# A change to a kernel

A Trainium2 kernel in raw Bass. Each change is traced through the code before it is run; then its result is given, and at the end why.

## The inputs

From the reference program:

~~~python
kernel_name = 'mk_gnn_ffn_d1_gnn_r8_753b46'
~~~

The reference program's inputs, by name, type and shape:

~~~text
x: float32 [6250, 256]
src: int32 [200000]
dst: int32 [200000]
L0_gnn_W_l: float32 [256, 256]
L0_gnn_b_l: float32 [256]
L0_gnn_W_r: float32 [256, 256]
L0_gnn_ln_gamma: float32 [256]
L0_gnn_ln_beta: float32 [256]
L0_ffn_gate_w: float32 [256, 8]
L0_ffn_gate_b: float32 [8]
L0_ffn_w1: float32 [8, 256, 1024]
L0_ffn_b1: float32 [8, 1024]
L0_ffn_w2: float32 [8, 1024, 256]
L0_ffn_b2: float32 [8, 256]
~~~

## The kernel

This version passes the check below. Parts that the changes do not touch are left out, as marked.

~~~python
import math
from contextlib import ExitStack
import concourse.bass as bass
from concourse import mybir
F32 = mybir.dt.float32
I32 = mybir.dt.int32
F16 = mybir.dt.float16
ALU = mybir.AluOpType
ACT = mybir.ActivationFunctionType
AX = mybir.AxisListType
P = 128
N, D = 6250, 256
E = 200000
X, F = 8, 1024
CAP = -(-5 * N // (4 * X))
EPS = 1e-5
NT = -(-N // P)
# ... lines 18 to 20 left out
ROW = D + 4
PROB, TOKEN, RSTD, NMR = D, D + 1, D + 2, D + 3
NOBODY = 1 << 20
G = 8
# ... lines 25 to 31 left out
RSQRT_GUESS = 0x5F3759DF
SCALE = 4096.0
COUNT_SCALE = 16.0
# ... lines 35 to 46 stand in the diff
    m = expected(lo, hi)
    return math.ceil((m + 4 * math.sqrt(m)) / P)
GROUP_CHUNKS = [[chunks_for(t * P + q * GD, t * P + (q + 1) * GD) for q in range(TG)] for t in range(T)]
TILE_CHUNKS = [sum(c) for c in GROUP_CHUNKS]
TILE_COL = [sum(TILE_CHUNKS[:t]) for t in range(T + 1)]
COUNT_COLS = TILE_COL[T]
GATHER_CHUNKS = [chunks_for(t * P, (t + 1) * P) for t in range(T, NT)]
GATHER_COL = [sum(GATHER_CHUNKS[:u]) for u in range(NT - T + 1)]
GATHER_COLS = GATHER_COL[NT - T]
CAPS = [c for tile in GROUP_CHUNKS for c in tile] + GATHER_CHUNKS
# ... lines 57 to 66 stand in the diff
SLOTS = 6
ONEHOTS = 3
BLOCKS = -(-GATHER_COLS // COLS)
COUNT_BANKS = 4
TILE_OF = [u for u, c in enumerate(GATHER_CHUNKS) for _ in range(c)]
ROW_EDGES = 200
EDGE_ROWS = E // ROW_EDGES
EP = 125
EN = E // EP
# ... lines 76 to 86 stand in the diff
        dense = range(0)
        if t:
            turn, turns = mine.index(k) - 1, len(mine) - 1
            dense = range(NT * turn // turns, NT * (turn + 1) // turns) if turn >= 0 else range(0)
        at += n * chunk + len(dense) * source
# ... lines 92 to 101 left out
    while j < BLOCKS:
        out.append((None, T - 1, range(0), [j]))
        j += 1
    return out
STEPS = steps()
DENSE_DONE = {t: s for s, (_, t, dense, _) in enumerate(STEPS) if NT - 1 in dense}
# ... lines 108 to 114 stand in the diff
TAKE_DENSE, TAKE_TILE = {}, {}
for t_, s_ in DENSE_DONE.items():
    TAKE_DENSE.setdefault(min(max(s_ + 2, KEEP_STEP), len(STEPS) - 1), []).append(t_)
for u_, s_ in enumerate(TILE_DONE):
    later = TILE_FIRST[u_ + 2] if u_ + 2 < NT - T else len(STEPS) - 1
    take = min(max(s_ + 2, KEEP_STEP), later)
    assert take >= KEEP_STEP
# ... lines 122 to 129 stand in the diff
OPEN_BATCHES = [sum(batch_end(i) is None for i in range(k + 1)) for k in range(len(BATCHES))]
OPEN_BLOCKS = [sum(block_end(i) is None for i in range(j + 1)) for j in range(BLOCKS)]
class Own:
    def __init__(self, eng, sem):
        self.eng, self.sem, self.n, self.off, self.per = eng, sem, 0, None, None
    def __call__(self, ins):
        ins.then_inc(self.sem, 1)
        self.n += 1
        return ins
    def wait(self):
        self.eng.wait_ge(self.sem, self.n if self.off is None else self.off + self.n)
# ... lines 141 to 148 left out
def groups(eng, body, own=None, per=0):
# ... lines 150 to 157 left out
def staggered(eng, ahead, body, own=None, per=0):
# ... lines 159 to 172 left out
class Range:
# ... lines 174 to 176 left out
    def load(self, row):
        self.eng.load(self.regs, row)
        lo, hi = self.regs
        return (self.eng.snap(lo, min_val=0, max_val=NT - 1),
                self.eng.snap(hi, min_val=1, max_val=NT))
def gnn_moe(nc, x, src, dst, w_l, b_l, w_r, gamma, beta, gate_w, gate_b, w1, b1, w2, b2, out):
    ctx = ExitStack()
    with ctx:
        def sb(name, shape, dt=F32):
            return ctx.enter_context(nc.sbuf_tensor(name, shape, dt))
        def ps(name, shape):
            return ctx.enter_context(nc.psum_tensor(name, shape, F32))
        def sem(name):
            return ctx.enter_context(nc.semaphore(name))
        xn_table = nc.dram_tensor("xn_table", (N, 2 * D), F16).ap()
        slot_table = nc.dram_tensor("slot_table", (X * CAP, ROW), F32).ap()
# ... lines 193 to 198 stand in the diff
        rows_flat = sb("rows", [P, NT * ROW])
        rows = rows_flat[:, :].rearrange("p (t d) -> p t d", t=NT)
        counts = rows_flat[:, 0:NT * P].bitcast(F16).rearrange("p (b h d) -> p b h d", b=2, h=NT)
        hot = rows_flat[:, NT * P:NT * P + HOT_BATCHES * BATCH * HOT // 2].bitcast(F16).rearrange(
            "p (s w) -> p s w", w=HOT)
        assert NT * P + HOT_BATCHES * BATCH * HOT // 2 <= NT * ROW
# ... lines 205 to 207 left out
        sums_flat = sb("sums", [P, (NT + 1) * CNT])
# ... lines 209 to 213 left out
        assert (2 * G + 2 * HALF) * D <= SLOTS * COLS * GROW // 2
        stage_flat = sb("stage", [P, 2 * G * ROW])
        stage = stage_flat[:, :].rearrange("p (b g d) -> p b g d", b=2, g=G)
        o = 0
        codes = stage_flat[:, o:o + COUNT_COLS].bitcast(I32)
# ... lines 219 to 242 stand in the diff
        ranges = sb("ranges", [EP, EN // ROW_EDGES, 2], I32)
        again = sb("again", [1, 1], I32)
        lanes_now = sb("lanes_now", [P, len(LARGE)])
        over_sb = sb("over", [P, 4])
# ... lines 247 to 272 left out
        var = sb("var", [P, G])
        rs2 = sb("rs", [P, 2, G])
        nt_ = sb("nt_", [P, G])
        nmr2 = sb("nmr", [P, 2, G])
        rs, nmr = rs2[:, 0, :], nmr2[:, 0, :]
# ... lines 278 to 286 stand in the diff
        o = 4 * EN
        firsts_wide = sums_flat[:, o:o + EDGE_ROWS]
# ... lines 289 to 305 stand in the diff
                "p (t e) -> p t e", e=X)
        picked, score, descend, before, place = (route(k) for k in range(5))
        notfirst = route(5).rearrange("p t e -> p (t e)").rearrange("p (e t) -> p e t", e=X)
        slot_ix = sb("slot_ix", [P, NT], I32)
        token_ix = sb("token_ix", [P, NT], I32)
# ... lines 311 to 333 left out
        pC = [pH[0], pH[1], pT[0], pT[1]]
        pD, pB, pA = pR[0], pR[1], [pS, pG]
        x_in = [sem(f"x_in{g}") for g in range(len(GROUPS))]
# ... lines 337 to 344 stand in the diff
        norm_found, xn_ready, high_ready, pieces_ready, xs_ready, xn_stored, transposed0, xT_sb0, r_ps0, r_sb0 = (
            sem(s) for s in ("norm_found", "xn_ready", "high_ready", "pieces_ready", "xs_ready", "xn_stored", "transposed0",
                             "xT_sb0", "r_ps0", "r_sb0"))
# ... lines 348 to 354 stand in the diff
        gathered = [sem(f"gathered{s}") for s in range(SLOTS)]
        onehot_ready, block_summed, gather_summed, gather_taken, sums_cleared = (sem(s) for s in (
            "onehot_ready", "block_summed", "gather_summed", "gather_taken", "sums_cleared"))
        over_found, over_ps, again_ready = sem("over_found"), sem("over_ps"), sem("again_ready")
        fb_in, fb_gathered, fb_hot_ready, fb_summed, fb_taken, fb_done, general_over = (sem(s) for s in (
            "fb_in", "fb_gathered", "fb_hot_ready", "fb_summed", "fb_taken", "fb_done", "general_over"))
        w_l_in, back, group_back = sem("w_l_in"), sem("back"), sem("group_back")
        sums_ready, mean_ready, xT_ps2, xT_sb2, f_ps, g_sb, x1_ready, x1_stored, x2_ready, gT_ps, gT_sb, gate_ps, gate_sb = (
            sem(s) for s in ("sums_ready", "mean_ready", "xT_ps2", "xT_sb2", "f_ps", "g_sb", "x1_ready", "x1_stored",
                             "x2_ready", "gT_ps", "gT_sb", "gate_ps", "gate_sb"))
        shifted, exped, picked_ready, counts_ps, slots_ready, dispatched = (sem(s) for s in (
            "shifted", "exped", "picked_ready", "counts_ps", "slots_ready", "dispatched"))
        weights_in = [sem(f"weights_in{b}") for b in range(2)]
        rows_in = [sem(f"rows_in{b}") for b in range(2)]
        in_normed, inT_ps, inT_sb, hid_ps, hid_sb, y_ps, y_taken, y_ready = (sem(s) for s in (
            "in_normed", "inT_ps", "inT_sb", "hid_ps", "hid_sb", "y_ps", "y_taken", "y_ready"))
        b1_set = sem("b1_set")
        scattered = [sem(f"scattered{b}") for b in range(2)]
        scatter_claimed, final_free = sem("scatter_claimed"), sem("final_free")
# ... lines 374 to 379 left out
        def block_free(eng, j):
            u = block_end(j)
            if u is None:
                eng.wait_ge(block_summed, OPEN_BLOCKS[j])
# ... lines 384 to 390 stand in the diff
            edges = dst.rearrange("(p n) -> p n", p=EP)
            sp.dma_start(dst_i.bitcast(I32), edges).then_inc(dst_in, 16)
            sp.dma_start(src_i.bitcast(I32), src.rearrange("(p n) -> p n", p=EP)).then_inc(src_in, 16)
            def load_x(g):
# ... lines 395 to 400 stand in the diff
            sp.wait_ge(firsts_made, 1)
# ... lines 402 to 407 stand in the diff
            sp.wait_ge(codes_made, 1)
            sp.dma_start(code_table.rearrange("(p n) -> p n", p=EP), code_i.bitcast(I32)).then_inc(code_stored, 16)
            for g in range(4, 6):
                load_x(g)
            sp.wait_ge(tail_cleared, 1)
# ... lines 413 to 430 stand in the diff
                c, at = GATHER_CHUNKS[u], GATHER_COL[u]
                first = sp.snap(start[0], min_val=0, max_val=E - P * c)
                for ix, of in ((src_ix, src), (dst_ix, dst)):
                    sp.dma_start(ix[:, at:at + c], of[bass.ds(first, P * c)].rearrange("(p c) -> p c", p=P)
                                 ).then_inc(gather_ix_in[k], 16)
            def store_xn(g):
                t0, nt = GROUPS[g]
                sp.wait_ge(pieces_ready, t0 + nt)
                if nt == G:
                    sp.dma_start(xn_table[t0 * P:(t0 + G) * P, :].rearrange("(t p) d -> p t d", p=P),
                                 pieces[:, t0:t0 + G, 0:2 * D]).then_inc(xn_stored, 16)
# ... lines 442 to 444 left out
            for g, (t0, nt) in enumerate(GROUPS):
# ... lines 446 to 449 left out
                for b, h0 in enumerate(range(0, nt, HALF)):
                    n = min(HALF, nt - h0)
                    sp.wait_ge(res_biased, t0 + h0 + n)
# ... lines 453 to 468 stand in the diff
                         fill[:, :].unsqueeze(1).to_broadcast([P, full, ROW])).then_inc(table_filled, 16)
            sp.dma_start(slot_table[full * P:X * CAP, :], fill[0:X * CAP - full * P, :]).then_inc(table_filled, 16)
            sp.wait_ge(ranges_stored, 16)
            sp.wait_ge(again_ready, 1)
            rows_again = sp.value_load(again[0:1, 0:1], min_val=1, max_val=EDGE_ROWS)
# ... lines 474 to 479 left out
            sp.wait_ge(tile_summed, T)
            def load_back(t0, nt, b, g):
                at = bass.ds(t0, nt) if nt > 1 else slice(t0, t0 + 1)
                sp.dma_start(resid[:, at, :], res_table[:, at, :]).then_inc(back, 16)
                sp.dma_start(rows[:, at, 0:D], rows_table[:, at, :]).then_inc(back, 16)
# ... lines 485 to 487 left out
            def store_x1(t0, nt, b, g):
                sp.wait_ge(x1_ready, g + 1)
                if nt == G:
                    sp.dma_start(out[bass.ds(t0 * P, G * P), :].rearrange("(t p) d -> p t d", p=P),
                                 rows[:, bass.ds(t0, G), 0:D]).then_inc(x1_stored, 16)
# ... lines 493 to 500 left out
            def load_rows(e, b):
                first = e * CAP
# ... lines 503 to 506 left out
                sp.dma_start(slot_rows[b][0:TOK_LAST, TOK_TILES - 1, :],
                             slot_table[bass.ds(first + full, TOK_LAST), :]).then_inc(rows_in[b], 16)
# ... lines 509 to 522 left out
        @block.gpsimd
        def _(pool):
# ... lines 525 to 537 stand in the diff
            nc.gpsimd.affine_select(out=ident[:, :], in_=ident[:, :], compare_op=ALU.not_equal, fill=1.0, base=0,
# ... lines 539 to 551 stand in the diff
                           allow_small_or_imprecise_dtypes=True).then_inc(pool_consts, 1)
            nc.gpsimd.iota(key16[:, :].rearrange("p (h d) -> p h d", d=GD), [[1, NT], [NT, GD]], base=0,
                           channel_multiplier=0, allow_small_or_imprecise_dtypes=True).then_inc(pool_consts, 1)
            nc.gpsimd.iota(tile_base[:, :], [[P, NT]], base=0, channel_multiplier=0,
                           allow_small_or_imprecise_dtypes=True).then_inc(pool_consts, 1)
            nc.gpsimd.iota(token_ix[:, :], [[P, NT]], base=0, channel_multiplier=1).then_inc(pool_consts, 1)
            for k, pattern in enumerate(PATTERNS):
                at, q = PATTERN_COL[k], 0
                while q < TG:
                    c = pattern[q]
                    n = next((m for m in range(q, TG) if pattern[m] != c), TG) - q
                    own(nc.gpsimd.iota(bases[:, at:at + n * c].rearrange("p (n c) -> p n c", c=c), [[NT, n], [0, c]],
                                       base=NT * q, channel_multiplier=0, allow_small_or_imprecise_dtypes=True))
                    at, q = at + n * c, q + n
# ... lines 566 to 569 left out
            nc.gpsimd.memset(fill[:, TOKEN:TOKEN + 1].bitcast(I32), NOBODY).then_inc(fill_ready, 1)
# ... lines 571 to 633 left out
        def _(pe):
            def transpose_rows(at, of, n, ready, at_rows=P):
                for k in range(DK):
                    last = nc.tensor.transpose(at[:, k * P:k * P + n], of[0:n, k * P:(k + 1) * P], ident[0:n, 0:n])
                return last.then_inc(ready, 1)
            pe.wait_ge(pool_consts, POOL_CONSTS)
# ... lines 640 to 642 left out
            for g, (t0, nt) in enumerate(GROUPS):
                for j in range(nt + 1):
# ... lines 645 to 648 left out
                    if j > 0:
# ... lines 650 to 652 left out
                        for k in range(DK):
                            done = nc.tensor.matmul(pR[c][:, 0:D], xT[:, c, k * P:(k + 1) * P], w_r_sb[:, k, :],
                                                    start=(k == 0), stop=(k == DK - 1))
                        done.then_inc(r_ps0, 1)
            def count_batch(s):
                t, c0, n = BATCHES[s]
# ... lines 659 to 672 stand in the diff
            def sum_sources(t, sources):
# ... lines 674 to 680 stand in the diff
                    nc.tensor.matmul(pD[:, 0:CNT], of, pieces[:, h, D:D + CNT], start=first, stop=False)
                    done = nc.tensor.matmul(pD[:, 0:D], of, pieces[:, h, 0:D], start=False, stop=last)
                    if last:
                        done.then_inc(tile_summed, 1)
            def sum_block(j):
                pe.wait_ge(gathered[j % SLOTS], 16 * (GATHER_COLS - j * COLS if j == BLOCKS - 1 else COLS)
                           + 16 * COLS * (j // SLOTS))
                pe.wait_ge(onehot_ready, j + 1)
                for k in range(j * COLS, min((j + 1) * COLS, GATHER_COLS)):
                    u = TILE_OF[k]
                    first, last = k == GATHER_COL[u], k == GATHER_COL[u + 1] - 1
                    of, rows_in_slot = onehot[:, j % ONEHOTS, k % COLS, :], gath[:, (j % SLOTS) * COLS + k % COLS, :]
# ... lines 693 to 695 left out
                    done = nc.tensor.matmul(pA[u % 2][:, 0:D], of, rows_in_slot[:, 0:D], start=False, stop=last)
                    if last:
                        done.then_inc(gather_summed, 1)
                    elif k % COLS == COLS - 1:
                        done.then_inc(block_summed, 1)
            def general():
# ... lines 702 to 706 left out
                with pe.Fori(0, rows_again) as j:
# ... lines 708 to 710 left out
                    with pe.Fori(*tiles.load(fb_range)):
                        pe.reg_add(item, item, 1)
                        pe.wait_ge(fb_hot_ready, pe.snap(item))
                        for c in range(FB_COLS):
                            nc.tensor.matmul(pB[:, 0:CNT], fb_hot[:, c, :], fb_gath[:, c, D:D + CNT],
                                             start=(c == 0), stop=False)
                            last = nc.tensor.matmul(pB[:, 0:D], fb_hot[:, c, :], fb_gath[:, c, 0:D],
# ... lines 718 to 752 left out
            def gate2(t0, nt, b, g):
                for j in range(nt + 1):
# ... lines 755 to 758 left out
                    if j > 0:
# ... lines 760 to 762 left out
                        for k in range(DK):
                            last = nc.tensor.matmul(pG[:, (j - 1) * X:j * X], x2T[:, (j - 1) % 2, k * P:(k + 1) * P],
# ... lines 765 to 777 left out
            def two_experts(i, last):
                for b in range(2):
# ... lines 780 to 782 left out
                    for h, (c0, cn) in enumerate(HALVES):
                        for f in range(FK):
                            u = h * FK + f
                            pe.wait_ge(hid_sb, i * (4 * FK) + b * 2 * FK + u + 1)
                            for k in range(DK):
                                done = nc.tensor.matmul(pH[u % 2][:, 0:cn], w1_sb[b][:, k, f * P:(f + 1) * P],
                                                        inT[:, k, c0:c0 + cn], start=(k == 0), stop=(k == DK - 1))
                            done.then_inc(hid_ps, 1)
                    for m in range(TOK_TILES):
# ... lines 792 to 799 left out
                        for f in range(FK):
                            done = nc.tensor.matmul(pR[m % 2][0:n, 0:D], hidden[:, f, m * P:m * P + n],
# ... lines 802 to 809 left out
        def _(act):
# ... lines 811 to 846 left out
                        nc.scalar.copy(res_stage[:, (j - 1) // HALF, (j - 1) % HALF, :],
                                       pR[(j - 1) % 2][:, 0:D]).then_inc(r_sb0, 1)
# ... lines 849 to 859 stand in the diff
                    else:
# ... lines 861 to 867 stand in the diff
            nc.scalar.copy(sums_flat[:, :], fill[:, 0:1].to_broadcast([P, (NT + 1) * CNT])).then_inc(sums_cleared, 1)
            for t in range(T):
# ... lines 870 to 935 left out
        def _(dve):
# ... lines 937 to 993 left out
            nc.vector.tensor_scalar(ranges[:, :, 1], ranges[:, :, 1], 1.0, None, ALU.add).then_inc(ranges_found, 1)
            def stats(g):
# ... lines 996 to 999 left out
                nc.vector.engine_nop().then_inc(norm_found, 1)
            def add_xn(g):
# ... lines 1002 to 1004 left out
                nc.vector.tensor_tensor(v, v, xn_stage[:, g % 2, 0:nt, :], ALU.add).then_inc(xs_ready, 1)
                dve.wait_ge(high_ready, g + 1)
# ... lines 1007 to 1019 stand in the diff
            nc.vector.tensor_copy(row_ix[:, :], row_found[:, 1, :]).then_inc(rows_found, 1)
            stats(1)
            dve.wait_ge(row_edges_in, 16 * ROUNDS)
            below_rows = below[:, 0:ROUNDS * ROW_EDGES].rearrange("p (r n) -> p r n", r=ROUNDS)
            own(nc.vector.tensor_tensor(below_rows, row_edges[:, :, :],
                                        thresholds[:, :].unsqueeze(2).to_broadcast([P, ROUNDS, ROW_EDGES]), ALU.is_lt))
# ... lines 1026 to 1049 stand in the diff
                t, c0, _ = BATCHES[k]
                n, b = min(PART, TILE_CHUNKS[t] - c0), PARTS.index(k) % 2
# ... lines 1052 to 1059 stand in the diff
                own(nc.vector.tensor_copy(lane_dup[:, b, 0:n, :], lane_i.bitcast(I32).unsqueeze(2).to_broadcast([P, n, 4])))
                own(nc.vector.tensor_scalar(key_f, key_i.bitcast(I32), KEY_UNIT, -float(t * TG * NT), ALU.mult, ALU.add))
                own.wait()
                own(nc.vector.tensor_tensor(key_dup[:, b, 0:n, :], key_f.unsqueeze(2).to_broadcast([P, n, 4]),
                                            bases[:, base:base + n].unsqueeze(2).to_broadcast([P, n, 4]), ALU.subtract))
                own.wait()
            PARTS = [k for k, (_, c0, _) in enumerate(BATCHES) if c0 % PART == 0]
            def one_hots(k):
                t, c0, n = BATCHES[k]
# ... lines 1069 to 1071 left out
                at = (k % HOT_BATCHES) * BATCH
                if k >= HOT_BATCHES:
                    batch_free(dve, k - HOT_BATCHES)
                for v, like, of, w in ((hot[:, at:at + n, 0:P], lane16, lane_dup, P), (hot[:, at:at + n, P:HOT], key16, key_dup, GW)):
                    done = nc.vector.tensor_tensor(
# ... lines 1077 to 1079 left out
                done.then_inc(hots_ready, 1)
            def gather_hots(j):
# ... lines 1082 to 1084 left out
                while k0 < k1:
                    u = TILE_OF[k0]
                    c, n = k0 - GATHER_COL[u], min(k1, GATHER_COL[u + 1]) - k0
                    if c == 0:
                        dve.wait_ge(gather_ix_in[0 if u < 3 else 1], 16 * 2 * (3 if u < 3 else NT - T - 3))
# ... lines 1090 to 1095 left out
                    done = nc.vector.tensor_tensor(
                        onehot[:, j % ONEHOTS, k0 % COLS:k0 % COLS + n, :].rearrange("p n (a b) -> p n a b", b=4),
                        lane16[:, :].rearrange("p (a b) -> p a b", b=4).unsqueeze(1).to_broadcast([P, n, P // 4, 4]),
                        rel_dup[:, u % 2, c:c + n, :].unsqueeze(2).to_broadcast([P, n, P // 4, 4]), ALU.is_equal)
                    k0 += n
                done.then_inc(onehot_ready, 1)
# ... lines 1102 to 1108 stand in the diff
                nc.vector.tensor_reduce(over_sb[:, 0:1], over_sb[:, 1:4], AX.X, ALU.max).then_inc(over_found, 1)
            def find_keep():
                dve.wait_ge(over_ps, 1)
# ... lines 1112 to 1118 left out
                nc.vector.engine_nop().then_inc(again_ready, 1)
                dve.wait_ge(sums_cleared, 1)
            def take_dense(t):
                dve.wait_ge(tile_summed, t + 1)
                nc.vector.scalar_tensor_tensor(sums[:, t, :], pD[:, 0:CNT], flags[:, 2:3], sums[:, t, :],
                                               ALU.mult, ALU.add).then_inc(dense_taken, 1)
            def take_tile(u):
                dve.wait_ge(gather_summed, u + 1)
                nc.vector.scalar_tensor_tensor(sums[:, T + u, :], pA[u % 2][:, 0:CNT], flags[:, 1:2], sums[:, T + u, :],
                                               ALU.mult, ALU.add).then_inc(gather_taken, 1)
# ... lines 1129 to 1317 left out
~~~

## The check

Each version is built for the chip and then run in the instruction-level simulator with its race detector on. The run must end, and the outputs must be finite and agree with the reference within bounds. A version can fail by a data race, a semaphore race, a deadlock, NaN or inf, wrong values, a read of memory that it has not written, or a refusal by the build. The simulator fills memory that was never written with NaN and refuses most reads of bytes that still belong to an earlier tile.

## Change 1, to the kernel above

~~~diff
--- before.py
+++ after.py
@@ -35,12 +35,14 @@
 MOST = 2048.0
 CNT = D + 1
 GROW = 2 * D + 2
-T = 24
-GD = 8
+T = 28
+GD = 4
 TG = P // GD
 GW = GD * NT
 NG = T * TG
-KEY_UNIT = 1.0 / GD
+PAIR = 2
+PG = TG // PAIR
+KEY_UNIT = 1.0 / 8
 def expected(lo, hi):
     return E * (math.sqrt(min(hi, N) / N) - math.sqrt(min(lo, N) / N))
 def chunks_for(lo, hi):
@@ -57,10 +59,11 @@
 NCAP = len(CAPS)
 PATTERNS = sorted(set(map(tuple, GROUP_CHUNKS)), reverse=True)
 PATTERN_COL = [sum(sum(p) for p in PATTERNS[:k]) for k in range(len(PATTERNS) + 1)]
-LARGE = [q for q in range(TG) if GROUP_CHUNKS[0][q] * P > MOST]
+PAIR_CHUNKS = [[sum(c[q * PAIR:(q + 1) * PAIR]) for q in range(PG)] for c in GROUP_CHUNKS]
+LARGE = [q for q in range(PG) if max(GROUP_CHUNKS[0][q * PAIR:(q + 1) * PAIR]) * P > MOST]
 assert LARGE == list(range(len(LARGE))) and max(c for tile in GROUP_CHUNKS[1:] for c in tile) * P <= MOST
 BATCH = 8
-HOT_BATCHES = 3
+HOT_BATCHES = 4
 HOT = P + GW
 PART = 8 * BATCH
 COLS = 4
@@ -76,11 +79,11 @@
 ROUNDS = -(-(NCAP + 1) // P)
 FB_COLS = 2
 FB_P = ROW_EDGES // FB_COLS
-assert EDGE_ROWS * ROW_EDGES == E == EP * EN and EN % ROW_EDGES == 0 and NG % (32 * ROUNDS) == 0
+assert EDGE_ROWS * ROW_EDGES == E == EP * EN and EN % ROW_EDGES == 0 and NCAP <= (P - 1) * ROUNDS
 BATCHES = [(t, c0, min(BATCH, TILE_CHUNKS[t] - c0)) for t in range(T) for c0 in range(0, TILE_CHUNKS[t], BATCH)]
 CHUNK_GROUP = [[q for q in range(TG) for _ in range(GROUP_CHUNKS[t][q])] for t in range(T)]
 def steps():
-    chunk, source, gathered, pace, lag = 0.20, 0.23, 0.24, 5.1, 2
+    chunk, source, gathered, pace, lag = 0.12, 0.23, 0.24, 6.0, 2
     out, at, j = [], 0.0, 0
     for k, (t, c0, n) in enumerate(BATCHES):
         mine = [i for i, b in enumerate(BATCHES) if b[0] == t]
@@ -108,7 +111,7 @@
 BLOCK_STEP = {j: s for s, (_, _, _, blocks) in enumerate(STEPS) for j in blocks}
 TILE_FIRST = [BLOCK_STEP[GATHER_COL[u] // COLS] for u in range(NT - T)]
 TILE_DONE = [BLOCK_STEP[(GATHER_COL[u + 1] - 1) // COLS] for u in range(NT - T)]
-LARGE_STEP = max(k for k, (t, c0, _) in enumerate(BATCHES) if t == 0 and c0 < sum(GROUP_CHUNKS[0][q] for q in LARGE))
+LARGE_STEP = max(k for k, (t, c0, _) in enumerate(BATCHES) if t == 0 and c0 < sum(PAIR_CHUNKS[0][q] for q in LARGE))
 OVER_STEP, OVER_PE_STEP, KEEP_STEP = LARGE_STEP + 3, LARGE_STEP + 4, LARGE_STEP + 6
 GENERAL_STEP = next(k for k, b in enumerate(BATCHES) if b[0] == 6)
 GENERAL_BLOCK = sum(len(s[3]) for s in STEPS[:GENERAL_STEP]) + 2
@@ -122,8 +125,8 @@
     TAKE_TILE.setdefault(take, []).append(u_)
 def batch_end(k):
     t, c0, n = BATCHES[k]
-    q = CHUNK_GROUP[t][c0 + n - 1]
-    return t * TG + q if c0 + n == TILE_CHUNKS[t] or CHUNK_GROUP[t][c0 + n] != q else None
+    q = CHUNK_GROUP[t][c0 + n - 1] // PAIR
+    return t * PG + q if c0 + n == TILE_CHUNKS[t] or CHUNK_GROUP[t][c0 + n] // PAIR != q else None
 def block_end(j):
     k = min((j + 1) * COLS, GATHER_COLS) - 1
     return TILE_OF[k] if k + 1 == GATHER_COLS or TILE_OF[k + 1] != TILE_OF[k] else None
@@ -193,6 +196,8 @@
         code_table = nc.dram_tensor("code_table", (E,), I32).ap()
         first_table = nc.dram_tensor("first_table", (EDGE_ROWS,), F32).ap()
         start_table = nc.dram_tensor("start_table", (ROUNDS * P,), I32).ap()
+        load_table = nc.dram_tensor("load_table", (ROUNDS * P,), I32).ap()
+        room_table = nc.dram_tensor("room_table", (ROUNDS * P,), F32).ap()
         range_table = nc.dram_tensor("range_table", (EDGE_ROWS, 2), I32).ap()
         rows_table = nc.dram_tensor("rows_table", (P, NT, D), F32).ap()
         res_table = nc.dram_tensor("res_table", (P, NT, D), F32).ap()
@@ -219,24 +224,27 @@
         o += COUNT_COLS
         src_ix = stage_flat[:, o:o + GATHER_COLS].bitcast(I32)
         o += GATHER_COLS
-        dst_ix = stage_flat[:, o:o + GATHER_COLS].bitcast(I32)
-        o += GATHER_COLS
-        decoded = [stage_flat[:, o + k * PART:o + (k + 1) * PART] for k in range(3)]
-        o += 3 * PART
         bases = stage_flat[:, o:o + PATTERN_COL[-1] // 2 + 1].bitcast(F16)
         o += PATTERN_COL[-1] // 2 + 1
+        start_row = stage_flat[0:1, o:o + NCAP].bitcast(I32)
+        o += NCAP
+        assert o <= 2 * G * ROW, o
+        o = NT * P + HOT_BATCHES * BATCH * HOT // 2
+        decoded = [rows_flat[:, o + k * PART:o + (k + 1) * PART] for k in range(3)]
+        o += 3 * PART
         lane_dup, key_dup, rel_dup = (
-            stage_flat[:, a:a + 4 * n].bitcast(F16).rearrange("p (b n k) -> p b n k", b=2, k=4)
+            rows_flat[:, a:a + 4 * n].bitcast(F16).rearrange("p (b n k) -> p b n k", b=2, k=4)
             for a, n in ((o, PART), (o + 4 * PART, PART), (o + 8 * PART, max(GATHER_CHUNKS))))
-        o += 8 * PART + 4 * max(GATHER_CHUNKS)
-        assert o <= 2 * G * ROW, o
+        assert o + 8 * PART + 4 * max(GATHER_CHUNKS) <= NT * ROW
         onehot = sb("onehot", [P, ONEHOTS, COLS, P], F16)
         lane16 = sb("lane16", [P, P], F16)
         key16 = sb("key16", [P, GW], F16)
         thresholds = sb("thresholds", [P, ROUNDS])
-        row_found = sb("row_found", [P, 5, ROUNDS])
+        row_found = sb("row_found", [P, 6, ROUNDS])
         row_ix = sb("row_ix", [P, ROUNDS], I32)
-        starts = sb("starts", [P, ROUNDS], I32)
+        starts = sb("starts", [P, 2, ROUNDS], I32)
+        next_start = sb("next_start", [P, ROUNDS], I32)
+        room = sb("room", [P, ROUNDS])
         next_first = sb("next_first", [EP, 2], I32)
         firsts = sb("firsts", [EP, EN // ROW_EDGES])
         ranges_f = sb("ranges_f", [EP, EN // ROW_EDGES, 2])
@@ -278,9 +286,8 @@
         rdeg = sb("rdeg", [P, NT])
         routing = sb("routing", [P, NT * X + 6 * NT])
         logits = routing[:, 0:NT * X].rearrange("p (t e) -> p t e", e=X)
+        dst_ix = routing[:, 0:GATHER_COLS].bitcast(I32)
         small = routing[:, NT * X:].rearrange("p (k t) -> p k t", k=6)
-        start_row = routing[0:1, 0:ROUNDS * P].bitcast(I32)
-        assert ROUNDS * P <= NT * X + 6 * NT
         fill = sb("fill", [P, ROW])
         o = 0
         dst_i, src_i, code_i, bad = (sums_flat[0:EP, k * EN:(k + 1) * EN] for k in range(4))
@@ -289,17 +296,16 @@
         row_edges = sums_flat[:, o + EDGE_ROWS:o + EDGE_ROWS + ROUNDS * ROW_EDGES].bitcast(I32).rearrange(
             "p (r n) -> p r n", r=ROUNDS)
         o += EDGE_ROWS + ROUNDS * ROW_EDGES
-        below = sums_flat[:, o:o + EDGE_ROWS]
-        o += EDGE_ROWS
+        below = sums_flat[:, o:o + max(EDGE_ROWS, ROUNDS * ROW_EDGES)]
+        o += max(EDGE_ROWS, ROUNDS * ROW_EDGES)
         w_r_sb = sums_flat[:, o:o + DK * D].rearrange("p (k d) -> p k d", k=DK)
         o += DK * D
         b_l_sb = sums_flat[:, o:o + D]
         beta_sb = sums_flat[:, o + D:o + 2 * D]
         o += 2 * D
-        room_row = sums_flat[0:1, o:o + NCAP]
-        o += NCAP
+        room_row = sums_flat[0:1, o:o + ROUNDS * P]
+        o += ROUNDS * P
         assert o <= (NT + 1) * CNT, o
-        latest_row, found_row, gap_row = (bad[0:1, k * 512:k * 512 + NCAP + 1] for k in range(3))
         n8 = NT * X
         def route(k):
             return stage_flat[:, k * n8:(k + 1) * n8].rearrange(
@@ -337,8 +343,8 @@
         dst_in, src_in, next_in, codes_made, code_stored, firsts_made, firsts_stored, firsts_in, rows_found, row_edges_in = (
             sem(s) for s in ("dst_in", "src_in", "next_in", "codes_made", "code_stored", "firsts_made", "firsts_stored",
                              "firsts_in", "rows_found", "row_edges_in"))
-        last_set, starts_found, starts_stored, starts_in, starts_ready, ranges_found, ranges_stored = (sem(s) for s in (
-            "last_set", "starts_found", "starts_stored", "starts_in", "starts_ready", "ranges_found", "ranges_stored"))
+        room_set, room_stored, room_in, last_set, starts_found, starts_stored, loads_stored, next_start_in, starts_ready, ranges_found, ranges_stored = (sem(s) for s in (
+            "room_set", "room_stored", "room_in", "last_set", "starts_found", "starts_stored", "loads_stored", "next_start_in", "starts_ready", "ranges_found", "ranges_stored"))
         consts_in, b1_in, table_filled, fill_ready, tail_cleared, pool_consts, pool_step, dve_step = (sem(s) for s in (
             "consts_in", "b1_in", "table_filled", "fill_ready", "tail_cleared", "pool_consts", "pool_step", "dve_step"))
         pe_passed, dve_passed, act_passed = sem("pe_passed"), sem("dve_passed"), sem("act_passed")
@@ -348,7 +354,7 @@
         r_biased, res_biased, rows_spilled, b1T_ps, b1T_sb, keys_set, ones_set = (sem(s) for s in (
             "r_biased", "res_biased", "rows_spilled", "b1T_ps", "b1T_sb", "keys_set", "ones_set"))
         res_spilled = [sem(f"res_spilled{b}") for b in range(2)]
-        codes_in = [sem(f"codes_in{k}") for k in range(3)]
+        codes_in = [sem(f"codes_in{t}") for t in range(T)]
         gather_ix_in = [sem(f"gather_ix_in{k}") for k in range(2)]
         hots_ready, hots_used, counts_ps1, counts_taken, tile_summed, dense_taken = (sem(s) for s in (
             "hots_ready", "hots_used", "counts_ps1", "counts_taken", "tile_summed", "dense_taken"))
@@ -384,7 +390,7 @@
             else:
                 eng.wait_ge(gather_summed, u + 1)
         CONSTS = 5 * 16
-        POOL_CONSTS = 9
+        POOL_CONSTS = 8
         block = ctx.enter_context(nc.Block())
         @block.sync
         def _(sp):
@@ -395,6 +401,8 @@
                 sp.dma_start(rows[:, g * G:(g + 1) * G, 0:D],
                              x[g * G * P:(g + 1) * G * P, :].rearrange("(t p) d -> p t d", p=P)).then_inc(x_in[g], 16)
             load_x(0)
+            sp.wait_ge(room_set, 1)
+            sp.dma_start(room_table.rearrange("(a n) -> a n", a=1), room_row).then_inc(room_stored, 16)
             sp.wait_ge(last_set, 1)
             sp.dma_start(next_first[0:EP - 1, :], edges[1:EP, 0:2]).then_inc(next_in, 16)
             load_x(1)
@@ -402,6 +410,8 @@
             sp.dma_start(first_table.rearrange("(p n) -> p n", p=EP), firsts[:, :]).then_inc(firsts_stored, 16)
             for g in range(2, 4):
                 load_x(g)
+            sp.wait_ge(room_stored, 16)
+            sp.dma_start(room[:, :], room_table.rearrange("(p r) -> p r", p=P)).then_inc(room_in, 16)
             sp.wait_ge(firsts_stored, 16)
             sp.dma_start(firsts_wide, first_table.rearrange("(a n) -> a n", a=1).to_broadcast([P, EDGE_ROWS])
                          ).then_inc(firsts_in, 16)
@@ -413,18 +423,23 @@
             sp.dma_start(rows[0:LAST, NT - 1, 0:D], x[(NT - 1) * P:N, :]).then_inc(x_in[6], 16)
             sp.wait_ge(ranges_found, 1)
             sp.dma_start(range_table.rearrange("(p n) w -> p n w", p=EP), ranges[:, :, :]).then_inc(ranges_stored, 16)
-            sp.wait_ge(starts_found, 1)
-            sp.dma_start(start_table.rearrange("(p r) -> p r", p=P), starts[:, :]).then_inc(starts_stored, 16)
+            sp.wait_ge(starts_found, 2)
+            sp.dma_start(start_table.rearrange("(p r) -> p r", p=P), starts[:, 0, :]).then_inc(starts_stored, 16)
+            sp.dma_start(load_table.rearrange("(p r) -> p r", p=P), starts[:, 1, :]).then_inc(loads_stored, 16)
+            sp.wait_ge(loads_stored, 16)
+            sp.dma_start(start_row, load_table[0:NCAP].rearrange("(a c) -> a c", a=1)).then_inc(starts_ready, 16)
             sp.wait_ge(starts_stored, 16)
-            sp.dma_start(start_row, start_table.rearrange("(a c) -> a c", a=1)).then_inc(starts_in, 16)
-            start = [sp.alloc_register(f"sp_start{q}") for q in range(TG)]
-            def count_codes(t, k):
-                sp.load(start, start_row[0:1, t * TG:(t + 1) * TG])
+            sp.dma_start(next_start[0:P - 1, :], start_table[1:1 + (P - 1) * ROUNDS].rearrange("(p r) -> p r", p=P - 1)
+                         ).then_inc(next_start_in, 16)
+            start = [sp.alloc_register(f"sp_start{q}") for q in range(16)]
+            def count_codes(t):
                 at = TILE_COL[t]
                 for q, c in enumerate(GROUP_CHUNKS[t]):
-                    first = sp.snap(start[q], min_val=0, max_val=E - P * c)
+                    if q % 16 == 0:
+                        sp.load(start, start_row[0:1, t * TG + q:t * TG + q + 16])
+                    first = sp.snap(start[q % 16], min_val=0, max_val=E - P * c)
                     sp.dma_start(codes[:, at:at + c], code_table[bass.ds(first, P * c)].rearrange("(p c) -> p c", p=P)
-                                 ).then_inc(codes_in[k], 16)
+                                 ).then_inc(codes_in[t], 16)
                     at += c
             def gather_ixs(u, k):
                 sp.load(start[0:1], start_row[0:1, NG + u:NG + u + 1])
@@ -453,16 +468,16 @@
                     sp.dma_start(res_table[:, t0 + h0:t0 + h0 + n, :], res_stage[:, b, 0:n, :]).then_inc(res_spilled[b], 16)
                 if g == 2:
                     sp.wait_ge(code_stored, 16)
-                    sp.wait_ge(starts_ready, 1)
-                    count_codes(0, 0)
+                    sp.wait_ge(starts_ready, 16)
+                    count_codes(0)
                     for u in range(3):
                         gather_ixs(u, 0)
             for t in range(1, 4):
-                count_codes(t, 1)
+                count_codes(t)
             for u in range(3, NT - T):
                 gather_ixs(u, 1)
             for t in range(4, T):
-                count_codes(t, 2)
+                count_codes(t)
             sp.wait_ge(fill_ready, 1)
             full = X * CAP // P
             sp.dma_start(slot_table[0:full * P, :].rearrange("(p t) d -> p t d", p=P),
@@ -525,13 +540,18 @@
             own = Own(pool, pool_step)
             nc.gpsimd.memset(rows[:, NT - 1, :], 0.0).then_inc(tail_cleared, 1)
             pool.wait_ge(tail_cleared, 1)
-            some = NG // ROUNDS
-            own(nc.gpsimd.iota(thresholds[:, :], [[GD, ROUNDS]], base=0, channel_multiplier=GD * ROUNDS,
-                               allow_small_or_imprecise_dtypes=True))
-            own.wait()
-            own(nc.gpsimd.iota(thresholds[some:P, :], [[P, ROUNDS]], base=T * P, channel_multiplier=P * ROUNDS,
-                               allow_small_or_imprecise_dtypes=True))
-            own.wait()
+            nc.gpsimd.iota(thresholds[:, :], [[GD, ROUNDS]], base=0, channel_multiplier=GD * ROUNDS,
+                           allow_small_or_imprecise_dtypes=True).then_inc(pool_consts, 1)
+            nc.gpsimd.iota(row_found[:, 0, :], [[P, ROUNDS]], base=T * P - NG * P, channel_multiplier=P * ROUNDS,
+                           allow_small_or_imprecise_dtypes=True).then_inc(pool_consts, 1)
+            k = 0
+            while k < ROUNDS * P:
+                c = CAPS[k] if k < NCAP else 0
+                n = next((m for m in range(k, NCAP) if CAPS[m] != c), NCAP if k < NCAP else ROUNDS * P) - k
+                own(nc.gpsimd.memset(room_row[:, k:k + n], float(P * c)))
+                k += n
+            own.wait()
+            nc.gpsimd.engine_nop().then_inc(room_set, 1)
             own(nc.gpsimd.memset(ones[:, :], 1.0))
             own(nc.gpsimd.memset(ident[:, :], 0.0))
             own.wait()
@@ -539,13 +559,6 @@
                                     pattern=[[-1, P]], channel_multiplier=1).then_inc(pool_consts, 1)
             nc.gpsimd.affine_select(out=upper[:, :], in_=ones[:, :], compare_op=ALU.is_ge, fill=0.0, base=0,
                                     pattern=[[1, P]], channel_multiplier=-1).then_inc(pool_consts, 1)
-            k = 0
-            while k < NCAP:
-                n = next((m for m in range(k, NCAP) if CAPS[m] != CAPS[k]), NCAP) - k
-                own(nc.gpsimd.memset(room_row[:, k:k + n], float(P * CAPS[k])))
-                k += n
-            own.wait()
-            nc.gpsimd.engine_nop().then_inc(pool_consts, 2)
             nc.gpsimd.iota(lane[:, :], [[1, P]], base=0, channel_multiplier=0,
                            allow_small_or_imprecise_dtypes=True).then_inc(pool_consts, 1)
             nc.gpsimd.iota(lane16[:, :], [[1, P]], base=0, channel_multiplier=0,
@@ -659,14 +672,15 @@
                 pe.wait_ge(hots_ready, s + 1)
                 for c in range(n):
                     q = CHUNK_GROUP[t][c0 + c]
-                    g = t * TG + q
-                    first, last = CHUNK_GROUP[t].index(q) == c0 + c, c0 + c + 1 == CHUNK_GROUP[t].index(q) + GROUP_CHUNKS[t][q]
+                    g, half = t * PG + q // PAIR, q % PAIR
+                    start = CHUNK_GROUP[t].index(q)
+                    first, last = start == c0 + c, c0 + c + 1 == start + GROUP_CHUNKS[t][q]
                     slot = (s % HOT_BATCHES) * BATCH + c
-                    if first and g >= COUNT_BANKS:
+                    if first and half == 0 and g >= COUNT_BANKS:
                         pe.wait_ge(counts_taken, g - COUNT_BANKS + 1)
-                    done = nc.tensor.matmul(pC[g % COUNT_BANKS][:, 0:GW], hot[:, slot, 0:P], hot[:, slot, P:HOT],
-                                            start=first, stop=last)
-                    if last:
+                    done = nc.tensor.matmul(pC[g % COUNT_BANKS][:, half * GW:(half + 1) * GW], hot[:, slot, 0:P],
+                                            hot[:, slot, P:HOT], start=first, stop=last)
+                    if last and half == PAIR - 1:
                         done.then_inc(counts_ps1, 1)
                     elif c == n - 1:
                         done.then_inc(hots_used, 1)
@@ -674,7 +688,7 @@
                 for h in sources:
                     first, last = h == 0, h == NT - 1
                     if first:
-                        pe.wait_ge(counts_taken, (t + 1) * TG)
+                        pe.wait_ge(counts_taken, (t + 1) * PG)
                         if t > 0:
                             pe.wait_ge(dense_taken, t)
                     of = counts[:, t % 2, h, :]
@@ -849,11 +863,11 @@
             def take_counts(t):
                 if t >= 2:
                     act.wait_ge(tile_summed, t - 1)
-                for q in range(TG):
-                    g = t * TG + q
+                for q in range(PG):
+                    g = t * PG + q
                     act.wait_ge(counts_ps1, g + 1)
-                    at = counts[:, t % 2, :, q * GD:(q + 1) * GD]
-                    of = pC[g % COUNT_BANKS][:, 0:GW].rearrange("p (h d) -> p h d", d=GD)
+                    at = counts[:, t % 2, :, q * PAIR * GD:(q + 1) * PAIR * GD].rearrange("p h (g d) -> p h g d", g=PAIR)
+                    of = pC[g % COUNT_BANKS][:, 0:PAIR * GW].rearrange("p (g h d) -> p h g d", g=PAIR, d=GD)
                     if t == 0 and q in LARGE:
                         nc.scalar.activation(at, of, ACT.Copy, scale=1.0 / COUNT_SCALE, accum_out=lanes_now[:, q:q + 1]
                                              ).then_inc(counts_taken, 1)
@@ -861,7 +875,8 @@
                         nc.scalar.activation(at, of, ACT.Copy, scale=1.0 / COUNT_SCALE).then_inc(counts_taken, 1)
             act.wait_ge(rows_spilled, 16 * len(GROUPS))
             act.wait_ge(res_biased, NT)
-            act.wait_ge(starts_ready, 1)
+            act.wait_ge(starts_found, 2)
+            act.wait_ge(room_stored, 16)
             act.wait_ge(code_stored, 16)
             act.wait_ge(ranges_stored, 16)
             act.wait_ge(fill_ready, 1)
@@ -1007,13 +1022,14 @@
                 nc.vector.scalar_tensor_tensor(pieces[:, t0:t0 + nt, D:2 * D], xn_stage[:, g % 2, 0:nt, :], SCALE,
                                                pieces[:, t0:t0 + nt, 0:D], ALU.mult, ALU.subtract
                                                ).then_inc(pieces_ready, nt)
+            dve.wait_ge(pool_consts, POOL_CONSTS)
+            own(nc.vector.tensor_tensor(thresholds[:, :], thresholds[:, :], row_found[:, 0, :], ALU.max))
             stats(0)
-            dve.wait_ge(pool_consts, POOL_CONSTS)
             dve.wait_ge(firsts_in, 16)
             for r in range(ROUNDS):
-                own(nc.vector.tensor_scalar(below, firsts_wide, thresholds[:, r:r + 1], None, ALU.is_lt))
-                own.wait()
-                own(nc.vector.tensor_reduce(row_found[:, 0, r:r + 1], below, AX.X, ALU.add))
+                own(nc.vector.tensor_scalar(below[:, 0:EDGE_ROWS], firsts_wide, thresholds[:, r:r + 1], None, ALU.is_lt))
+                own.wait()
+                own(nc.vector.tensor_reduce(row_found[:, 0, r:r + 1], below[:, 0:EDGE_ROWS], AX.X, ALU.add))
                 own.wait()
             own(nc.vector.tensor_scalar(row_found[:, 1, :], row_found[:, 0, :], -1.0, 0.0, ALU.add, ALU.max))
             own.wait()
@@ -1026,24 +1042,26 @@
             own.wait()
             own(nc.vector.tensor_reduce(row_found[:, 2, :], below_rows, AX.X, ALU.add))
             own.wait()
-            nc.vector.scalar_tensor_tensor(starts[:, :], row_found[:, 1, :], float(ROW_EDGES), row_found[:, 2, :],
-                                           ALU.mult, ALU.add).then_inc(starts_found, 1)
+            dve.wait_ge(room_in, 16)
+            own(nc.vector.scalar_tensor_tensor(row_found[:, 3, :], row_found[:, 1, :], float(ROW_EDGES), row_found[:, 2, :],
+                                               ALU.mult, ALU.add))
+            own(nc.vector.tensor_scalar(row_found[:, 4, :], room[:, :], -1.0, float(E), ALU.mult, ALU.add))
+            own.wait()
+            nc.vector.tensor_copy(starts[:, 0, :], row_found[:, 3, :]).then_inc(starts_found, 1)
+            nc.vector.tensor_tensor(starts[:, 1, :], row_found[:, 3, :], row_found[:, 4, :], ALU.min
+                                    ).then_inc(starts_found, 1)
             add_xn(0)
-            dve.wait_ge(starts_in, 16)
-            own(nc.vector.tensor_copy(found_row, start_row[:, 0:NCAP + 1]))
-            own(nc.vector.tensor_scalar(latest_row[:, 0:NCAP], room_row, -1.0, float(E), ALU.mult, ALU.add))
-            own.wait()
-            own(nc.vector.tensor_tensor(gap_row[:, 0:NCAP], found_row[:, 1:NCAP + 1], found_row[:, 0:NCAP], ALU.subtract))
-            own.wait()
-            own(nc.vector.tensor_tensor(gap_row[:, 0:NCAP], gap_row[:, 0:NCAP], room_row, ALU.subtract))
-            nc.vector.tensor_tensor(start_row[:, 0:NCAP], found_row[:, 0:NCAP], latest_row[:, 0:NCAP], ALU.min
-                                    ).then_inc(starts_ready, 1)
-            own.wait()
-            own(nc.vector.tensor_reduce(over_sb[0:1, 2:3], gap_row[:, 0:NCAP], AX.X, ALU.max))
             for g in range(1, len(GROUPS)):
                 if g + 1 < len(GROUPS):
                     stats(g + 1)
                 add_xn(g)
+            dve.wait_ge(next_start_in, 16)
+            own(nc.vector.tensor_tensor(row_found[0:P - 1, 5, :], next_start[0:P - 1, :], row_found[0:P - 1, 3, :], ALU.subtract))
+            own.wait()
+            own(nc.vector.tensor_tensor(row_found[0:P - 1, 5, :], row_found[0:P - 1, 5, :], room[0:P - 1, :], ALU.subtract))
+            own.wait()
+            own(nc.vector.tensor_reduce(over_sb[0:P - 1, 2:3], row_found[0:P - 1, 5, :], AX.X, ALU.max))
+            own(nc.vector.tensor_scalar(bases[:, :], bases[:, :], 0.5, None, ALU.mult))
             own(nc.vector.tensor_scalar(key16[:, :], key16[:, :], KEY_UNIT, None, ALU.mult))
             own.wait()
             def decode(k):
@@ -1052,8 +1070,7 @@
                 at = TILE_COL[t] + c0
                 base = PATTERN_COL[PATTERNS.index(tuple(GROUP_CHUNKS[t]))] + c0
                 lane_i, key_i, key_f = (v[:, 0:n] for v in decoded)
-                dve.wait_ge(codes_in[0 if t == 0 else 1 if t < 4 else 2],
-                            16 * TG * (1 if t == 0 else 3 if t < 4 else T - 4))
+                dve.wait_ge(codes_in[t], 16 * TG)
                 own(nc.vector.tensor_scalar(lane_i.bitcast(I32), codes[:, at:at + n], P - 1, None, ALU.bitwise_and))
                 own(nc.vector.tensor_scalar(key_i.bitcast(I32), codes[:, at:at + n], 7, None, ALU.logical_shift_right))
                 own.wait()
@@ -1102,7 +1119,7 @@
             def find_over():
                 dve.wait_ge(counts_taken, len(LARGE))
                 own(nc.vector.tensor_reduce(over_sb[:, 3:4], lanes_now[:, :], AX.X, ALU.max))
-                own(nc.vector.tensor_scalar(over_sb[0:1, 2:3], over_sb[0:1, 2:3], 0.0, None, ALU.is_gt))
+                own(nc.vector.tensor_scalar(over_sb[:, 2:3], over_sb[:, 2:3], 0.0, None, ALU.is_gt))
                 own.wait()
                 own(nc.vector.tensor_scalar(over_sb[:, 3:4], over_sb[:, 3:4], MOST / COUNT_SCALE, None, ALU.is_gt))
                 own.wait()
~~~

### Trace

1. Inventory, in diff order.
- Constants: `T` 24→28, `GD` 8→4, so `TG`=32, `GW`=4·49=196, `NG`=896. New `PAIR`=2, `PG`=16. `KEY_UNIT` stays 1/8 by value.
- `LARGE`, `LARGE_STEP` and `batch_end` work on pairs; `HOT_BATCHES`=4; pacing changes.
- Two DRAM tables are added. `start_row` moves into stage, `dst_ix` into `routing`, and `decoded`, `lane_dup`, `key_dup`, `rel_dup` into `rows_flat`.
- `row_found`, `starts`, `room`, `next_start`, `below` and `room_row` are new or resized.
- Semaphores: room, loads and next-start are new, `codes_in` is one per tile, `POOL_CONSTS` 9→8.
- SP: room and start transfers, register loads in 16s.
- Pool: two threshold iotas, earlier room memsets.
- PE: two groups per `pC` bank. ACT: paired copies.
- DVE: max of thresholds, gap work per partition, `bases` halved, `decode` waits, `find_over` over all partitions.

2. Thresholds. `NCAP` = 896 + 21 = 917, so `ROUNDS` = 8 and 917 ≤ 127·8 holds. Entry i gets 4i from the first iota and 128i + 3584 − 114688 from the second. At i=0 the max is 0. At i=896 both are 3584. At i=917 it is 6272, above N, so the search gives E. The max is the correct piecewise threshold.

3. Is `row_found[:, 0, :]` ready for DVE? Its iota is the second `pool_consts` increment. The wait is for 8. The increments now are thresholds, row_found, ident, upper, lane, lane16, key16, tile_base, token_ix, which is nine. Threshold 8 therefore leaves only `token_ix` outside. Each increment is on one Pool queue, and the Trainium skill (GPSIMD) says per-Q7 FIFO, with completion after all eight cores. Every operand printed as used just after this wait is among the first eight. `token_ix` belongs to dispatch, whose lines are left out. By then DVE has waited on `sums_cleared`, which ACT posts after `fill_ready`, a later Pool instruction. This is a slack count with a plausible later cover, not a shown failure.

4. Room row. Memsets cover 0 to 916 by equal capacity and 917 to 1023 with 0. `own.wait()` precedes the nop that posts `room_set`, SP stores after `room_set`, and loads after `room_stored` reaches 16. DVE waits for `room_in` before reading. ACT waits for `room_stored` before clearing `sums_flat`. These accesses are ordered.

5. Sums space: 4·1600 + 1000 + 1600 + 1600 + 512 + 512 + 1024 = 12648, and the tile holds 50·257 = 12850. The row overlay: 6272 + 4·8·324/2 = 11456, then 192, then 512, then about 92, or 12252 ≤ 12740. Both asserts hold.

6. Starts. `row_found[:,3]` and `[:,4]` are written, `own.wait()` follows, then both `starts` halves are written, posting 2. SP waits for 2 before storing, then for `loads_stored` and `starts_stored` before the reads. The `next_start` read covers elements 1 to 1016, in a table of 1024. Last real entry 916 compares with entry 917 = E. Padding entries have room 0 and gap 0. The gap rule keeps its meaning.

7. `find_over` compares `over_sb[:, 2:3]` on 128 partitions while the gap reduce writes 127. Is partition 127 unwritten? The unchanged `tensor_reduce(over_sb[:, 0:1], over_sb[:, 1:4], ...)` already reads column 2 on every partition, though the old code filled it only on partition 0, so an initial fill must stand in the left-out lines.

8. Register loads. For `q` = 0 and 16, 16 values from `t*32+q` are loaded. `q` = 31 uses register 15. Each tile posts 32·16 on its own `codes_in[t]`, and `decode` waits for `16 * TG` = 512. The counts match.

9. Paired counts. Bank use is 2·196 = 392 fp32, within 512. Half 1 opens with `start=True`. The Trainium skill (PSUM) says this clears bits over the bank, not data. Half 0 is complete by then, since chunks are in group order, so its sums remain. The bank wait happens only at half 0, and `counts_ps1` posts once at the end of half 1. ACT waits `g + 1` and reads both halves. `sum_sources` waits `(t+1)*PG`. `batch_end` returns a pair only when the batch ends a pair, matching the `hots_used` branch.

10. Moved scratch. `decode` now writes `rows_flat` from column 11456, row tile 44 onward. Those tiles are also sources of the row spill. The wait for `rows_spilled` on DVE, if any, stands in the left-out lines of `one_hots` or its caller. This is an open race risk that the printed lines cannot settle.

11. `bases` is scaled in place on DVE before the `codes_in` wait. The ordering with the Pool iotas depends on left-out lines. The new write is followed by `own.wait()` before `decode` reads it.

12. Key arithmetic. `key16` holds h + 49·d. The old code took key/8 with `bases` 49q for groups of 8 destinations: 8·49/8 = 49. So the raw key advances 49 per destination, whatever the group width. The old tile offset was `t * TG * NT` = 784t, equal to 128·49·t/8.
With the new numbers the raw key of the first destination in tile t is 6272t, and key/8 = 784t. Group base: 4·49·q/8 = 24.5q, which the halved `bases` gives. `key16`/8 matches as well.
But the unchanged line reads `key_f, key_i..., KEY_UNIT, -float(t * TG * NT)`, and now `TG * NT` = 32·49 = 1568.

13. By hand. t=0: offset 0, correct. t=1, q=0, d=0, h=0: key_f = 784 − 1568 = −784, while `key16` spans 0 to 24.375, so there is no match. t=14: 10976 − 21952 = −10976. t=27: error −21168. Can an out-of-group edge match by accident? A match in tile 1 needs raw key near 12544, a destination of tile 2, and the chunks loaded cover tile 1 ranges plus little excess. The one-hot key rows are therefore all zero.

14. Consequence. `counts` for tiles 1 to 27 are zero but finite. `tile_summed` still posts, so nothing hangs. Could the key encoding in left-out lines use `GD` to cancel this? In-group spacing 49/8 from `key16` and the halved bases both fix the raw step at 49 per destination, so a linear key cannot suit the tile offset too. Neither overflow flag depends on tile 1 or later counts, so the general path does not restore them.

15. Weighing. The tile offset fails on every schedule: nodes 128 to 3583 receive no neighbour sum, giving finite but wrong aggregation. The possible races of steps 3, 10 and 11 rest on left-out waits. The forecast is wrong values, with a data race on the moved scratch next.

Verdict before the run: it gives wrong values (chance of passing: 7 in 100).

### Result

The version read memory that it had not written, or went out of bounds.

~~~text
RuntimeError: Attempt to read data for sbuf tensor stage (id: 10) accessed memory that's partially uninitialized
~~~

## Trying a fix

The message names `stage`, partly unwritten. `bases` there has `PATTERN_COL[-1] // 2 + 1` fp32 words, hence two F16 elements beyond `PATTERN_COL[-1]` when that is even and one when it is odd. The Pool iotas fill exactly `PATTERN_COL[-1]` elements. The change's new halving reads `bases[:, :]`, padding included; `decode` never reads that tail. A repair can bound this read, since nothing needs the padding. The slice does so without another write. A second stale size is mended too: step 12 holds that `t * TG * NT` is now 1568t, while raw key 6272t times `KEY_UNIT` is 784t. Writing the offset from `P` and `KEY_UNIT` frees it from the group width.

~~~diff
--- before.py
+++ after.py
@@ -1062,5 +1062,5 @@
             own.wait()
             own(nc.vector.tensor_reduce(over_sb[0:P - 1, 2:3], row_found[0:P - 1, 5, :], AX.X, ALU.max))
-            own(nc.vector.tensor_scalar(bases[:, :], bases[:, :], 0.5, None, ALU.mult))
+            own(nc.vector.tensor_scalar(bases[:, 0:PATTERN_COL[-1]], bases[:, 0:PATTERN_COL[-1]], 0.5, None, ALU.mult))
             own(nc.vector.tensor_scalar(key16[:, :], key16[:, :], KEY_UNIT, None, ALU.mult))
             own.wait()
@@ -1076,5 +1076,5 @@
                 own.wait()
                 own(nc.vector.tensor_copy(lane_dup[:, b, 0:n, :], lane_i.bitcast(I32).unsqueeze(2).to_broadcast([P, n, 4])))
-                own(nc.vector.tensor_scalar(key_f, key_i.bitcast(I32), KEY_UNIT, -float(t * TG * NT), ALU.mult, ALU.add))
+                own(nc.vector.tensor_scalar(key_f, key_i.bitcast(I32), KEY_UNIT, -float(t * P * NT) * KEY_UNIT, ALU.mult, ALU.add))
                 own.wait()
                 own(nc.vector.tensor_tensor(key_dup[:, b, 0:n, :], key_f.unsqueeze(2).to_broadcast([P, n, 4]),
~~~

The halving now reads only elements that the iotas write, and every tile's key offset is 784t, exact in fp32. No space or semaphore count changes. What remains is what the early stop may have hidden: `decode` writing the moved scratch in `rows_flat` before the spill ends, and the order between the Pool iotas and the halving. Both rest on left-out waits, so a pass is somewhat more likely than not. Chance of passing: 62 in 100.

The patched version passed the check.

The run confirms that the two hunks together pass, though the patched version was not run on a chip. The slice cures the unwritten read and gives up nothing. The new offset equals 784t for every tile and keeps the groups of 4. No run tested either hunk alone, so the key error rests on arithmetic.

## Why change 1 failed

The deciding rule, no read of unwritten memory, comes from the check and the message. Before the change the padding existed too, but the printed readers took only `bases[:, base:base + n]`, which ends at or before `PATTERN_COL[-1]`.

The second fault breaks a rule of the code's own arithmetic: the tile offset, the group bases and `key16` must count the same 49 raw keys per destination, 128 destinations per tile. Before the change `TG * NT` was 16·49 = 784, which met it only because the group width 8 was also the divisor in `KEY_UNIT`.

By the code, a chip would only halve stale padding in place, inside `bases`' own columns, and no printed line uses it. The first fault is an objection of the checker only. The key offset would give wrong counts on a chip as well, by the same arithmetic. A chip was not run.

The trace in hindsight. Step 11 missed the fault that the run met. It visited the line ("`bases` is scaled in place on DVE before the `codes_in` wait") but asked only about its order against the Pool iotas and `decode`. It did not ask whether the iotas fill all of `bases[:, :]`. The allocation and the iota loop's end, both printed, were enough to see the difference.

Steps 12 and 13 stand on recount: 784t against 1568t, an error of −784 at t=1 and −21168 at t=27. It is a real second fault, which the patched version mends. Its wrong values were not run, since the simulator stopped earlier. Step 15 erred in ranking it first: wrong values show only when outputs are compared, after the bad read.

The recounts in steps 3, 5 and 8 hold. The race detector reported none of the races that steps 3, 10 and 11 left open: the patched version keeps the same waits and the same moved scratch, and it passed. The data race that step 15 ranked second did not show in that run.

To carry over. When a change adds a whole-tile read or in-place update of a buffer, compare the slice with the elements that its writers fill, not only the order of the accesses. A size rounded up, as here for a bitcast, can leave elements that no writer reaches.
